# A change to a kernel

A Trainium2 kernel in raw Bass. Each change is traced through the code before it is run; then its result is given, and at the end why.

## The inputs

From the reference program:

~~~python
kernel_name = 'mk_macaron_d1_jaxref_r4_be4fd2'
~~~

The reference program's inputs, by name, type and shape:

~~~text
L0_attn_x: float32 [2, 4096, 256]
L0_attn_Wq: float32 [256, 256]
L0_attn_Wk: float32 [256, 256]
L0_attn_Wv: float32 [256, 256]
L0_attn_Wb: float32 [256, 4]
L0_attn_conv_q_w: float32 [256, 1, 4]
L0_attn_conv_k_w: float32 [256, 1, 4]
L0_attn_conv_v_w: float32 [256, 1, 4]
L0_attn_rms_w: float32 [64]
L0_attn_Wo: float32 [256, 256]
L0_ffn_gate_w: float32 [256, 8]
L0_ffn_w1: float32 [8, 256, 128]
L0_ffn_w2: float32 [8, 128, 256]
L0_ffn_w3: float32 [8, 256, 128]
~~~

## The kernel

This version passes the check below. Parts that the changes do not touch are left out, as marked.

~~~python
from contextlib import ExitStack
import concourse.bass as bass
from concourse import mybir
P = 128
B, L, DM = 2, 4096, 256
NT = B * L // P
KC = DM // P
E, HF = 8, 128
TPB = 4
TB = TPB * P
H, D, KW = 4, 64, 4
PR = H // 2
NB = NT // TPB
GB = 8
NG = NT // GB
NTP = NT + E
# ... lines 17 to 24 stand in the diff
F32R = mybir.dt.float32r
I32 = mybir.dt.int32
# ... lines 27 to 29 left out
def wait(eng, sem, value):
    if not (isinstance(value, int) and value <= 0):
        eng.wait_ge(sem, value)
def pass_by(eng, passed):
    eng.sem_inc(passed, 1)
# ... lines 35 to 42 left out
class Kept:
    def __init__(self, ctx, nc):
        def sb(n, shape, dt=F32):
            return ctx.enter_context(nc.sbuf_tensor(n, shape, dt))
# ... lines 47 to 53 left out
        self.ends = sb("ends", [P, 2, E])
    def semaphore(self, n):
# ... lines 56 to 61 left out
class Fresh:
    def __init__(self, wq, wk, wv, wb, cq, ck, cv, rms_w, wo, gate_w, w1, w2, w3):
# ... lines 64 to 70 stand in the diff
            return ctx.enter_context(nc.sbuf_tensor(f"{name}_{n}", shape, dt))
        def sem(n):
            return kept.semaphore(f"{name}_{n}")
        def sems(n, k):
            return [sem(f"{n}{j}") for j in range(k)]
        ident = kept.ident
# ... lines 77 to 80 left out
        before = sb("before", [P, P])
        ones = sb("ones", [P, P])
        rank = sb("rank", [P, E])
        zero = sb("zero", [P, ROW])
        first_row = sb("first_row", [P, 2, E])
        tile_no = sb("tile_no", [P, 2, NTP])
        tile_row = sb("tile_row", [P, 2, NTP])
# ... lines 88 to 90 left out
        tab = sb("tab", [P, 2, NTL], I32)
        xb = sb("xb", [P, 4, GB, ROW])
        stats = sb("stats", [P, GB, 6])
        mv = sb("mv", [P, 4, GB, 2])
        var_eps = sb("var_eps", [P, GB])
        rstd = sb("rstd", [P, 4, GB])
        xn = sb("xn", [P, 3, GB, DM])
# ... lines 98 to 117 left out
        slot = sb("slot", [P, 2, GB])
# ... lines 119 to 121 left out
        ntile = sb("ntile", [P, 2, 2 * E])
        end1 = sb("end1", [P, 2, 2 * E])
        end2 = sb("end2", [P, 2, 2 * E])
        end4 = sb("end4", [P, 2, 2 * E])
        skip = sb("skip", [P, 2, E - 1])
# ... lines 127 to 136 stand in the diff
        to = sb("to", [P, 8, TPB], I32)
        sil = xn[:, 0, 0:2].rearrange("p j d -> p (j d)").rearrange("p (j h) -> p j h", j=TPB)
        hid = xn[:, 0, 2:6].rearrange("p j d -> p (j d)").rearrange("p (k j h) -> p k j h", k=2, j=TPB)
        hhi = sb("hhi", [P, 2, TB], F32R)
        hlo = sb("hlo", [P, 2, TB], F32R)
        if first_stage:
            astage = flat[:, 6 * TPB * DM:8 * TPB * DM].rearrange("p (j c d) -> p j c d", j=4, c=KC)
# ... lines 144 to 152 left out
        yb = pt("yb", [P, TPB, DM])
# ... lines 154 to 156 left out
        x_loaded = sems("x_loaded", 4)
        consts, cleared, id_set = sem("consts"), sem("cleared"), sem("id_set")
        g_loaded, w_loaded, w_hi, w_lo = (sem(n) for n in ("g_loaded", "w_loaded", "w_hi", "w_lo"))
        stats_part, stats_ready, rstd_part, rstd_ready, xn_ready = (sem(n) for n in (
            "stats_part", "stats_ready", "rstd_part", "rstd_ready", "xn_ready"))
        xT_done, xT_ready, lg_done, lg_read = (sem(n) for n in ("xT_done", "xT_ready", "lg_done", "lg_read"))
        pick, mask_ready, exp_ready, pos_done = (sem(n) for n in ("pick", "mask_ready", "exp_ready", "pos_done"))
        scl_part, scl_ready, row_part, row_made = (sem(n) for n in ("scl_part", "scl_ready", "row_part", "row_made"))
# ... lines 165 to 187 stand in the diff
        def table_row(k, which, engine, most):
            _, got = nc.values_load_multi_w_load_instructions(
                tab[0:1, which, TPB * k:TPB * (k + 1)], engines=[engine], min_val=0, max_val=most,
                skip_runtime_bounds_check_because="the table holds sums of at most seven ones, and rows of the lists")
            return got
        @block.sync
        def _(sp):
            def load_x(m):
# ... lines 196 to 204 stand in the diff
                sp.dma_start(bstage[:], fresh.wb.rearrange("(c p) n -> p c n", p=P)).then_inc(attn_loaded, 16)
                for j, w in enumerate((fresh.ck, fresh.cv, fresh.cq)):
                    sp.dma_start(kept.taps[:, j], w.rearrange("(r p) o k -> p r (o k)", p=P)).then_inc(attn_loaded, 16)
                for h in range(2):
                    sp.dma_start(rms2[h * D:(h + 1) * D, :], fresh.rms_w.rearrange("(d o) -> d o", o=1))\
                      .then_inc(attn_loaded, 16)
            if first_stage:
                load_x(0)
                sp.dma_start(gws[:], fresh.gate_w.rearrange("(c p) e -> p c e", p=P)).then_inc(g_loaded, 16)
                for m in range(1, 4):
                    load_x(m)
            for q in range(KC):
                for h, w in enumerate((fresh.w1, fresh.w3)):
                    sp.dma_start(stage[:, :, q, h * HF:(h + 1) * HF],
                                 w.rearrange("e (c p) h -> c p e h", p=P)[q]).then_inc(w_loaded, 16)
            sp.dma_start(stage[:, :, 2, :], fresh.w2.rearrange("e h d -> h e d")).then_inc(w_loaded, 16)
            if first_stage:
                for m in range(4, NG):
                    load_x(m)
            sp.wait_ge(tab_ready, 1)
# ... lines 225 to 237 stand in the diff
            sp.wait_ge(w_lo, E)
            for k in range(NST):
# ... lines 240 to 245 stand in the diff
        def _(pe):
            def turn_tokens(m, h):
                if h == 0:
                    pe.wait_ge(xn_ready, m + 1)
                wait(pe, xT_ready, 2 * (m - 1) + h + 1)
                for j in range(TPB):
                    for q in range(KC):
                        last = pe.transpose(both[:, h, q, j * P:(j + 1) * P],
                                            xn[:, m % 3, TPB * h + j, q * P:(q + 1) * P], ident[:])
# ... lines 255 to 266 left out
            def positions(m):
                pe.wait_ge(consts, CONSTS)
# ... lines 269 to 300 left out
            def turn_hidden(k):
                pe.wait_ge(hid_ready, k + 1)
                if k == 0 and first_stage:
                    pe.wait_ge(lg_read, 2 * NG)
                wait(pe, hhi_ready, k)
                wait(pe, hlo_ready, k)
                for j in range(TPB):
                    last = pe.transpose(ht[:, j * P:(j + 1) * P], hid[:, k % 2, j, :], ident[:])
                last.then_inc(hT_done, 1)
# ... lines 310 to 316 stand in the diff
                                         ws[:, bass.ds(experts[j], 1), a, 2].rearrange("p o d -> p (o d)"),
                                         start=(j % 2 == 0 and t == 0), stop=(t == 2), skip_group_check=True)
                last.then_inc(down_done, 1)
            if first_stage:
# ... lines 321 to 334 left out
            pe.wait_ge(tab_ready, 3)
# ... lines 336 to 351 left out
        def _(dve):
# ... lines 353 to 415 left out
            def row_ends(m):
                factors, addends = (xb[:, m % 4, :, DM + 1 + n:DM + 5:2] for n in range(2))
                dve.tensor_copy(xb[:, m % 4, :, DM], goal[:, GB * m:GB * (m + 1)]).then_inc(row_made, 1)
                dve.wait_ge(scl_ready, m + 1)
                dve.tensor_tensor(factors, scl[:].rearrange("p r j -> p j r"),
                                  rstd[:, m % 4].unsqueeze(2).broadcast_to([P, GB, 2]), ALU.mult).then_inc(row_made, 1)
# ... lines 422 to 424 left out
            def places(m):
                n = ROWS * m
                dve.wait_ge(pos_done, m + 1)
                dve.tensor_tensor(row[:], pos[:, 0:2 * GB * E].rearrange("p (r j e) -> p r j e", r=2, e=E),
                                  nextrow[:, m % 2].unsqueeze(2).broadcast_to([P, 2, GB, E]), ALU.add).then_inc(row_part, 1)
                dve.tensor_tensor(nextrow[:, (m + 1) % 2], nextrow[:, m % 2],
                                  pos[:, 2 * GB * E:2 * (GB + 1) * E].rearrange("p (r e) -> p r e", r=2), ALU.add)\
                   .then_inc(row_part, 1)
                dve.wait_ge(row_part, n + 2)
                dve.tensor_tensor(chosen[:], choice, row[:], ALU.mult).then_inc(row_part, 1)
                dve.wait_ge(row_part, n + 3)
                dve.tensor_reduce(slot[:], chosen[:], AX.X, ALU.add).then_inc(row_part, 1)
# ... lines 437 to 442 stand in the diff
                    dve.wait_ge(row_part, ROWS * NG)
                dve.tensor_copy(fill[:], end.rearrange("p r e -> p (r e)")).then_inc(tab_ready, 1)
                dve.tensor_tensor(count[:], end, first_row[:], ALU.subtract).then_inc(table, 1)
                dve.wait_ge(table, 1)
                dve.tensor_scalar(count_i[:], count[:], P - 1.0, None, ALU.add).then_inc(table, 1)
                dve.wait_ge(table, 2)
                dve.tensor_scalar(count_i[:], count_i[:], 7, None, ALU.arith_shift_right).then_inc(table, 1)
                dve.wait_ge(table, 3)
                dve.tensor_copy(ntile[:, :, E:], count_i[:]).then_inc(table, 1)
                dve.wait_ge(table, 4)
                dve.tensor_scalar(skip[:], ntile[:, :, E:2 * E - 1], -float(P), float(REGION), ALU.mult, ALU.add)\
                   .then_inc(table, 1)
                dve.tensor_tensor(end1[:, :, E:], ntile[:, :, E:], ntile[:, :, E - 1:2 * E - 1], ALU.add).then_inc(table, 1)
                dve.wait_ge(table, 6)
                dve.tensor_tensor(end2[:, :, E:], end1[:, :, E:], end1[:, :, E - 2:2 * E - 2], ALU.add).then_inc(table, 1)
                dve.wait_ge(table, 7)
                dve.tensor_tensor(end4[:, :, E:], end2[:, :, E:], end2[:, :, E - 4:2 * E - 4], ALU.add).then_inc(table, 1)
                dve.wait_ge(table, 8)
                shape = [P, 2, NTP, E - 1]
                dve.tensor_tensor(past, tile_no[:].unsqueeze(3).broadcast_to(shape),
                                  end4[:, :, E:2 * E - 1].unsqueeze(2).broadcast_to(shape), ALU.is_ge).then_inc(table, 1)
                dve.wait_ge(table, 9)
                dve.tensor_tensor(skipped, past, skip[:].unsqueeze(2).broadcast_to(shape), ALU.mult)\
                   .then_inc(table, 1)
                dve.tensor_reduce(expert[:], past, AX.X, ALU.add).then_inc(table, 1)
                dve.wait_ge(table, 11)
# ... lines 469 to 484 stand in the diff
                dve.tensor_tensor(xlo[:, k % 2], tr, xhi[:, k % 2].bitcast(F32), ALU.subtract).then_inc(xlo_ready, 1)
            def hidden(k):
                dve.wait_ge(sil_ready, k + 1)
                wait(dve, hT_done, k - 1)
                dve.tensor_tensor(hid[:, k % 2], hp[:, :, HF:], sil, ALU.mult).then_inc(hid_ready, 1)
            def low_hidden(k):
# ... lines 491 to 503 stand in the diff
                    dve.tensor_scalar(astage[:, 3], astage[:, 3], rms2[:, 0:1], None, ALU.mult).then_inc(attn_scaled, 1)
                else:
                    dve.wait_ge(attn_hi, k - 10)
                    hi, lo, raw = attention_sets[k - 11]
                    dve.tensor_tensor(lo, raw, hi.bitcast(F32), ALU.subtract).then_inc(attn_lo, 1)
            if first_stage:
# ... lines 510 to 516 left out
            dve.wait_ge(cleared, 8 if first_stage else 4)
            dve.wait_ge(consts, CONSTS)
# ... lines 519 to 540 left out
            low_part(0)
            goals(1)
# ... lines 543 to 556 stand in the diff
                act.wait_ge(xT_done, 2 * m + h + 1)
                wait(act, lg_done, 2 * (m - 1) + h + 1)
                act.activation(xT[:, h], both[:, h], ACT.Copy).then_inc(xT_ready, 1)
            def exps(m):
                act.wait_ge(pick, PICK * m + 5)
# ... lines 562 to 564 left out
            def split_high(e):
                if e == 0:
                    act.wait_ge(w_loaded, 16 * 5)
                act.activation(ws[:, e, 0], stage[:, e], ACT.Copy).then_inc(w_hi, 1)
            def scaled(k):
                act.wait_ge(row_loaded[k % 5], 16 * TPB * (k // 5 + 1))
# ... lines 571 to 579 left out
            def high_part(k):
                act.wait_ge(tr_done, k + 1)
                wait(act, up_done, k - 1)
                act.activation(xhi[:, k % 2], tr, ACT.Copy).then_inc(xhi_ready, 1)
# ... lines 584 to 586 left out
                act.activation(sil, hp[:, :, 0:HF], ACT.Silu).then_inc(sil_ready, 1)
            def high_hidden(k):
# ... lines 589 to 598 stand in the diff
                hi, _, raw = attention_sets[k - 11]
                act.activation(hi, raw, ACT.Copy).then_inc(attn_hi, 1)
            if first_stage:
# ... lines 602 to 616 left out
            high_part(0)
            scaled(2)
# ... lines 619 to 626 stand in the diff
                if k + 3 < NST:
# ... lines 628 to 634 stand in the diff
                pool.wait_ge(stats_ready, m + 1)
                wait(pool, row_made, 3 * (m - 3))
                pool.tensor_scalar(var_eps[:], mv[:, m % 4, :, 1], EPS, None, ALU.add).then_inc(rstd_part, 1)
                pool.wait_ge(rstd_part, m + 2)
                pool.tensor_tensor(rstd[:, m % 4], var_eps[:], mhalf[:], ALU.pow).then_inc(rstd_ready, 1)
            def scatter(m):
                pool.wait_ge(row_part, ROWS * (m + 1))
                pool.wait_ge(row_made, 3 * (m + 1))
                for r in range(2):
                    for j in range(GB):
                        pool.indirect_dma_start(
                            out=xrows, out_offset=bass.IndirectOffsetOnAxis(ap=slots[:, m % 2, r, j:j + 1], axis=0),
                            in_=xb[:, m % 4, j, :], in_offset=None).then_inc(scattered[m % 4], 16)
                        if m == 0 and r == 0 and j == 3:
# ... lines 649 to 665 stand in the diff
                pool.wait_ge(id_set, 1)
                pool.affine_select(out=ident[:], in_=ident[:], compare_op=ALU.not_equal, fill=1.0, base=0,
                                   pattern=[[-1, P]], channel_multiplier=1).then_inc(id_set, 1)
                inverse_std(0)
                pool.memset(before[:], 1.0).then_inc(consts, 1)
                pool.wait_ge(consts, 1)
                pool.affine_select(out=before[:], in_=before[:], compare_op=ALU.is_ge, fill=0.0, base=-1,
                                   pattern=[[1, P]], channel_multiplier=-1).then_inc(consts, 1)
                pool.memset(ones[:], 1.0).then_inc(consts, 1)
                inverse_std(1)
                pool.iota(rank[:], [[-1, E]], base=E, channel_multiplier=0, allow_small_or_imprecise_dtypes=True)\
                    .then_inc(consts, 1)
                pool.iota(nextrow[:, 0].rearrange("p r e -> p (r e)"), [[REGION, 2 * E]], base=0, channel_multiplier=0,
                          allow_small_or_imprecise_dtypes=True).then_inc(consts, 1)
                pool.iota(goal[:], [[P, NT]], base=0, channel_multiplier=1,
                          allow_small_or_imprecise_dtypes=True).then_inc(consts, 1)
            pool.iota(first_row[:].rearrange("p r e -> p (r e)"), [[REGION, 2 * E]], base=0, channel_multiplier=0,
                      allow_small_or_imprecise_dtypes=True).then_inc(consts, 1)
            pool.iota(tile_no[:], [[0, 2], [1, NTP]], base=0, channel_multiplier=0, allow_small_or_imprecise_dtypes=True)\
                .then_inc(consts, 1)
            for r in range(2):
# ... lines 687 to 694 stand in the diff
                    scatter(m)
                    if m + 3 < NG:
# ... lines 697 to 703 stand in the diff
    NBK = P // SB
    BP = NBK * 2 * H
    NQ = 9
    with ctx:
        def sb(n, shape, dt=F32):
            return ctx.enter_context(nc.sbuf_tensor(f"{name}_{n}", shape, dt))
        def sem(n):
            return kept.semaphore(f"{name}_{n}")
        def sems(n, k):
            return [sem(f"{n}{j}") for j in range(k)]
        wqkv, wbs, wos, taps, ident = kept.wqkv, kept.wbs, kept.wos, kept.taps, kept.ident
        below = sb("below", [P, P])
        upto = sb("upto", [P, P])
        same16 = sb("same16", [P, P])
        same32 = sb("same32", [P, P])
# ... lines 719 to 726 stand in the diff
        rstd = sb("rstd", [P, 2])
        xn = sb("xn", [P, 2, DM])
# ... lines 729 to 774 left out
        xres = sb("xres", [P, 2, 2, DM])
        gws = sb("gws", [P, KC, E])
        colsum = sb("colsum", [P, E])
        before = sb("before", [P, P])
# ... lines 779 to 808 left out
        slot = sb("slot", [P, 2, GB])
        slots = sb("slots", [P, 2, GB], I32)
        xg = sb("xg", [P, GB, ROW])
# ... lines 812 to 814 left out
        tp = pt("tp", [P, 2, 512])
        sc = pt("sc", [P, 2, 512])
# ... lines 817 to 823 stand in the diff
             "stats_part", "stats_ready", "rstd_part", "rstd_ready", "xn_ready", "xT_done", "xhi_ready", "xlo_ready",
             "qkv_done", "beta_done", "hist_ready", "raw_ready", "tap0_ready", "conv_step", "bth_ready", "bT_done",
             "beta_ready", "silu_ready", "kx_ready", "turned", "sq_ready", "ss_ready", "ktok_ready", "kn_ready",
             "rk_ready", "cc_ready", "vtok_ready", "vn_ready"))
        gram_done, gram_read, tx_done, tx_ready, u64_done, tc_ready = (
            sems(n, 2) for n in ("gram_done", "gram_read", "tx_done", "tx_ready", "u64_done", "tc_ready"))
        blocks_out, blocks_in, solve_step, inv_out, r16_ready, tc_part = (sem(n) for n in (
            "blocks_out", "blocks_in", "solve_step", "inv_out", "r16_ready", "tc_part"))
        (n16_ready, n32_ready, x16_done, x16_ready, u16_done, r32_first, r32_ready, r32b_ready, t32_done, x32_done, i32_ready, x32_ready,
         u32_done, tu_part, tu_ready) = (sem(n) for n in (
             "n16_ready", "n32_ready", "x16_done", "x16_ready", "u16_done", "r32_first", "r32_ready", "r32b_ready", "t32_done", "x32_done",
             "i32_ready", "x32_ready", "u32_done", "tu_part", "tu_ready"))
        passed = sem("passed")
        ks_done, r_ready, mid_done, mid_ready, ds_done, s_ready = (
            sems(n, 2) for n in ("ks_done", "r_ready", "mid_done", "mid_ready", "ds_done", "s_ready"))
        osum_ready = sem("osum_ready")
        (o_done, osq_ready, oms_ready, ovar_part, og_ready, on_ready, oT_done, othi_ready, otlo_ready, y_done,
         y_read, res_loaded, stored) = (sem(n) for n in (
             "o_done", "osq_ready", "oms_ready", "ovar_part", "og_ready", "on_ready", "oT_done", "othi_ready",
             "otlo_ready", "y_done", "y_read", "res_loaded", "stored"))
        g_set, g_loaded, colsum_done, colsum_ready = (sem(n) for n in ("g_set", "g_loaded", "colsum_done", "colsum_ready"))
        (gT_done, gT_ready, glg_done, glg_read, gstats_part, gmv_ready, gvar_ready, grstd_ready, gnorm_part, gpick,
         gmask_ready, gexp_ready, gscl_part, gscl_ready, gpos_done, grow_part, grow_made, xg_loaded, gscattered) = (
            sem(n) for n in ("gT_done", "gT_ready", "glg_done", "glg_read", "gstats_part", "gmv_ready", "gvar_ready",
                             "grstd_ready", "gnorm_part", "gpick", "gmask_ready", "gexp_ready", "gscl_part",
                             "gscl_ready", "gpos_done", "grow_part", "grow_made", "xg_loaded", "gscattered"))
# ... lines 850 to 863 stand in the diff
        def steps_of(eng, body):
            def go(i, c, f, g, t, s, u, v):
# ... lines 866 to 876 left out
            for c in range(4):
                go(NS // 4 - 1, c, c < 1, c < 2, c < 3, True, True, True)
            go(NS // 4, 0, False, False, False, False, True, True)
            for c in range(1, 3):
                go(NS // 4, c, False, False, False, False, False, True)
        @block.sync
        def _(sp):
# ... lines 884 to 900 stand in the diff
                sp.dma_start(o_v[m], xres[:, par % 2]).then_inc(stored, 16)
            def load_batch(v):
                n = v[0]
                hold(stored, 64 * (n + 1))
                hold(gscattered, 16 * 2 * GB * n)
                for s in range(2):
                    sp.dma_start(xg[:, s:GB:2, 0:DM], x2_v[n, s]).then_inc(xg_loaded, 16)
# ... lines 908 to 915 left out
            def take_blocks(g):
# ... lines 917 to 919 left out
                sp.dma_start(small[:], n_dram.rearrange("b g r c -> (b g) r c")).then_inc(blocks_in, 16)
            def collect_inverses(g):
# ... lines 922 to 926 left out
                sp.dma_start(r_dram.rearrange("r b g c -> (b g) r c"), inv[:, 1]).then_inc(inv_out, 16)
                hold(r32_first, m)
                hold(r32_ready, m)
                hold(inv_out, 32 * (m + 1))
                for i in range(4):
                    sp.dma_start(r16b[32 * i + SB:32 * (i + 1), i], r_dram[:, 2 * i + 1].rearrange("r g c -> r (g c)"))\
                      .then_inc(r16_ready, 16)
                sp.dma_start(i16[:].rearrange("p i t -> p (i t)").rearrange("p (i t) -> p i t", t=SB)[:, 0:32:10],
                             i_dram[0:NBK:2].rearrange("b g r c -> (g r) b c")).then_inc(r16_ready, 16)
# ... lines 936 to 946 stand in the diff
                    take_blocks(g)
                if s:
                    store_result(s)
                if v and v[1] == 1:
# ... lines 951 to 957 stand in the diff
            hold(gscattered, 16 * 2 * NT)
        @block.tensor
        def _(pe):
            def x_turn(f):
                m = f[0]
                pe.wait_ge(xn_ready, m + 1)
# ... lines 964 to 1198 left out
            def body(f, g, t, s, u, v):
# ... lines 1200 to 1250 left out
                if t and isinstance(t[0], int) and t[0] == 0:
                    column_sums()
            steps_of(pe, body)
        @block.vector
# ... lines 1255 to 1264 stand in the diff
                    last = dve.bn_aggr(mv[:, s, :], stats[:, s, :])
                last.then_inc(stats_ready, 1)
            def norm_in(f):
                m, par, turn = f
# ... lines 1269 to 1275 stand in the diff
                m = f[0]
                dve.wait_ge(xhi_ready, m + 1)
# ... lines 1278 to 1503 left out
            def gate_row_ends(v):
# ... lines 1505 to 1509 left out
                dve.tensor_scalar(xg[:, :, DM], xg[:, :, DM], 4.0 * P, None, ALU.add).then_inc(grow_made, 1)
# ... lines 1511 to 1515 left out
            def gate_places(v):
# ... lines 1517 to 1519 left out
                wait(dve, grow_part, ROWS * n)
                dve.tensor_tensor(row[:], sc[:, 1, 2 * E:a].rearrange("p (r j e) -> p r j e", r=2, e=E),
                                  kept.ends[:].unsqueeze(2).broadcast_to([P, 2, GB, E]), ALU.add).then_inc(grow_part, 1)
                dve.wait_ge(grow_part, ROWS * n + 1)
                dve.tensor_tensor(kept.ends[:], kept.ends[:], sc[:, 1, a:b].rearrange("p (r e) -> p r e", r=2), ALU.add)\
                   .then_inc(grow_part, 1)
                dve.wait_ge(grow_part, ROWS * n + 2)
                dve.tensor_tensor(chosen[:], choice, row[:], ALU.mult).then_inc(grow_part, 1)
                dve.wait_ge(grow_part, ROWS * n + 3)
                dve.tensor_reduce(slot[:], chosen[:], AX.X, ALU.add).then_inc(grow_part, 1)
# ... lines 1530 to 1535 stand in the diff
            def clear_buffers():
                for s in range(2):
                    dve.memset(state[:, s], 0.0).then_inc(s_ready[s], 1)
                for buf in (mid, r16b, i16, i32, tu, r32b):
# ... lines 1540 to 1552 stand in the diff
            dve.wait_ge(zeroed, 1)
            def body(f, g, t, s, u, v):
                more = f and not (isinstance(f[0], int) and f[0] + 1 >= NS)
                if g:
                    if isinstance(g[0], int) and g[0] == 0:
# ... lines 1558 to 1571 left out
                    gate_sums(v)
                if u:
# ... lines 1574 to 1581 stand in the diff
                    norm_stats(after(f))
                if t:
# ... lines 1584 to 1626 left out
                if t and isinstance(t[0], int) and t[0] == 0:
                    column_sums_out()
            steps_of(dve, body)
        @block.scalar
# ... lines 1631 to 1641 stand in the diff
                wait(act, qkv_done, 3 * m)
                act.activation(xhi[:].rearrange("p c t -> p (c t)"), fr[:, 0, :], ACT.Copy).then_inc(xhi_ready, 1)
            def raw_out(f, j):
# ... lines 1645 to 1647 left out
                act.activation(raw[:, j].rearrange("p r s t -> p (r s) t")[:, :, KW - 1:],
                               fr[:, (2, 0, 1)[j], :].rearrange("p (g t) -> p g t", t=P), ACT.Copy).then_inc(raw_ready, 1)
# ... lines 1650 to 1658 left out
            def beta_tanh(f):
# ... lines 1660 to 1662 left out
                act.activation(bth[:], fr[0:H, 1, 0:2 * P], ACT.Tanh, scale=0.5).then_inc(bth_ready, 1)
# ... lines 1664 to 1758 left out
            def body(f, g, t, s, u, v):
                more = f and not (isinstance(f[0], int) and f[0] + 1 >= NS)
# ... lines 1761 to 1803 left out
        def _(pool):
# ... lines 1805 to 1809 left out
            def select(view, pattern, base, mult, op=ALU.is_ge, fill=0.0):
                link(pool.affine_select(out=view, in_=view, compare_op=op, fill=fill, base=base, pattern=pattern,
                                        channel_multiplier=mult))
# ... lines 1813 to 1868 left out
            pool.iota(kept.ends[:].rearrange("p r e -> p (r e)"), [[REGION, 2 * E]], base=0, channel_multiplier=0,
                      allow_small_or_imprecise_dtypes=True).then_inc(g_set, 1)
            pool.iota(xg[:].rearrange("p (c s) d -> p c s d", s=2)[:, :, :, DM], [[P, 4], [L, 2]], base=-4 * P,
                      channel_multiplier=1, allow_small_or_imprecise_dtypes=True).then_inc(g_set, 1)
# ... lines 1873 to 1908 left out
            def out_factor(st):
# ... lines 1910 to 1916 left out
                pool.tensor_tensor(osum[:], ovar[:], oeps[:], ALU.add).then_inc(osum_ready, 1)
# ... lines 1918 to 1921 left out
            def body(f, g, t, s, u, v):
                more = f and not (isinstance(f[0], int) and f[0] + 1 >= NS)
# ... lines 1924 to 1935 left out
                if v and v[1] != 1:
                    last = isinstance(v[0], int) and v[0] == NS // 4 - 1
                    gate_scatter(v, range(16) if last else {2: range(4), 3: range(4, 10), 0: range(10, 16)}[v[1]])
            steps_of(pool, body)
# ... lines 1940 to 1959 stand in the diff
def kernel(**inputs):
# ... lines 1961 to 1976 left out
~~~

## The check

Each version is built for the chip and then run in the instruction-level simulator with its race detector on. The run must end, and the outputs must be finite and agree with the reference within bounds. A version can fail by a data race, a semaphore race, a deadlock, NaN or inf, wrong values, a read of memory that it has not written, or a refusal by the build. The simulator fills memory that was never written with NaN and refuses most reads of bytes that still belong to an earlier tile.

## Change 1, to the kernel above

~~~diff
--- before.py
+++ after.py
@@ -17,8 +17,8 @@
 NTL = 2 * NTP
 NSP = NTP // TPB
 NST = 2 * NSP
-REGION = B * L + (E + 1) * P
-ROW = DM + 5
+REGION = B * L + 2 * P
+ROW = DM + 6
 NROWS = 2 * E * REGION
 EPS = 1e-5
 F32 = mybir.dt.float32
@@ -64,7 +64,7 @@
         self.wq, self.wk, self.wv, self.wb, self.wo, self.rms_w = wq, wk, wv, wb, wo, rms_w
         self.cq, self.ck, self.cv = cq, ck, cv
         self.gate_w, self.w1, self.w2, self.w3 = gate_w, w1, w2, w3
-def ffn(nc, name, src, xrows, sums, others_of, kept, fresh, first_stage):
+def ffn(nc, name, src, xrows, partial, sums, kept, fresh, first_stage):
     ctx = ExitStack()
     with ctx:
         def sb(n, shape, dt=F32):
@@ -127,10 +127,12 @@
         past, skipped = (xT[:].rearrange("p h c t -> p (h c t)")[:, n * NTL * (E - 1):(n + 1) * NTL * (E - 1)]
                          .rearrange("p (r t e) -> p r t e", r=2, e=E - 1) for n in range(2))
         rows = sb("rows", [P, 2, NTP])
+        last_row = sb("last_row", [P, 2])
         expert = sb("expert", [P, 2, NTP])
         xin = raw_w[:, 0:5 * TPB * ROW].rearrange("p (k j d) -> p k j d", k=5, j=TPB)
         flat = xb[:].rearrange("p k j d -> p (k j d)")
         ys = flat[:, 0:4 * TPB * DM].rearrange("p (k j d) -> p k j d", k=4, j=TPB)
+        parts = flat[:, 6 * TPB * DM:8 * TPB * DM].rearrange("p (k j d) -> p k j d", k=2, j=TPB)
         xs = flat[:, 4 * TPB * DM:6 * TPB * DM].rearrange("p (k j d) -> p k j d", k=2, j=TPB)
         xhi = sb("xhi", [P, 2, KC, TB], F32R)
         xlo = sb("xlo", [P, 2, KC, TB], F32R)
@@ -165,23 +167,19 @@
         scattered = sems("scattered", 4)
         table, tab_ready, filled = (sem(n) for n in ("table", "tab_ready", "filled"))
         row_loaded, stored, xs_ready = sems("row_loaded", 5), sems("stored", 4), sem("xs_ready")
+        part_loaded = sems("part_loaded", 2)
         (to_ready, tr_done, xhi_ready, xlo_ready, up_done, sil_ready, hid_ready, hT_done, hhi_ready, hlo_ready,
-         down_done, y_first, y_second) = (sem(n) for n in (
+         down_done, y_ready) = (sem(n) for n in (
              "to_ready", "tr_done", "xhi_ready", "xlo_ready", "up_done", "sil_ready", "hid_ready", "hT_done",
-             "hhi_ready", "hlo_ready", "down_done", "y_first", "y_second"))
+             "hhi_ready", "hlo_ready", "down_done", "y_ready"))
         if first_stage:
             attn_loaded, attn_scaled, attn_hi, attn_lo = (sem(n) for n in (
                 "attn_loaded", "attn_scaled", "attn_hi", "attn_lo"))
-        PICK, ROWS = 11, 5
-        CONSTS = 12 if first_stage else 6
+        PICK, ROWS = 11, 6
+        CONSTS = 13 if first_stage else 7
         TERMS = [(0, 0), (0, 1), (1, 0)]
         x_v = src.rearrange("(n j p) d -> n p j d", j=GB, p=P)
         block = ctx.enter_context(nc.Block())
-        def wait_results(eng, n):
-            if n <= NSP:
-                wait(eng, y_first, n)
-            else:
-                eng.wait_ge(y_second, n - NSP)
         def wait_scattered(eng):
             for b in range(4):
                 eng.wait_ge(scattered[b], 16 * 2 * GB * (NG // 4))
@@ -196,9 +194,19 @@
                 wait(sp, scattered[m % 4], 16 * 2 * GB * (m // 4))
                 sp.dma_start(xb[:, m % 4, :, 0:DM], x_v[m]).then_inc(x_loaded[m % 4], 16)
             def load_rows(k):
-                wait_results(sp, k - 4)
+                wait(sp, y_ready, k - 4)
                 for j, r in enumerate(table_row(k, 1, mybir.EngineType.SP, NROWS - P)):
                     sp.dma_start(xin[:, k % 5, j], xrows[bass.ds(r, P)]).then_inc(row_loaded[k % 5], 16)
+            def load_parts(k):
+                if k == NSP:
+                    for b in range(4):
+                        sp.wait_ge(stored[b], 16 * TPB * ((NSP + 3 - b) // 4))
+                    if first_stage:
+                        sp.wait_ge(attn_lo, 5)
+                elif k > NSP + 1:
+                    sp.wait_ge(y_ready, k - 1)
+                for j, r in enumerate(table_row(k, 1, mybir.EngineType.SP, NROWS - P)):
+                    sp.dma_start(parts[:, k % 2, j], partial[bass.ds(r, P)]).then_inc(part_loaded[k % 2], 16)
             def load_attention_weights():
                 for j, w in enumerate((fresh.wk, fresh.wv, fresh.wq, fresh.wo)):
                     sp.dma_start(astage[:, j], w.rearrange("(c p) n -> p c n", p=P)).then_inc(attn_loaded, 16)
@@ -225,13 +233,16 @@
             for r in range(2):
                 _, ends = nc.values_load_multi_w_load_instructions(
                     fill[0:1, r * E:(r + 1) * E], engines=[mybir.EngineType.SP], min_val=0,
-                    max_val=NROWS - (E + 1) * P,
+                    max_val=NROWS - 2 * P,
                     skip_runtime_bounds_check_because="a list's end lies in its own part of the rows")
                 for e in range(E):
-                    n = 1 if e < E - 1 else 1 + E
+                    n = 1 if e < E - 1 else 2
                     sp.dma_start(xrows[bass.ds(ends[e], n * P)].rearrange("(n p) d -> p n d", p=P),
                                  zero[:].unsqueeze(1).broadcast_to([P, n, ROW])).then_inc(filled, 16)
-            sp.wait_ge(filled, 16 * 2 * E)
+                    if r == 1:
+                        sp.dma_start(partial[bass.ds(ends[e], n * P)].rearrange("(n p) d -> p n d", p=P),
+                                     zero[:, 0:DM].unsqueeze(1).broadcast_to([P, n, DM])).then_inc(filled, 16)
+            sp.wait_ge(filled, 16 * 3 * E)
             sp.wait_ge(tab_ready, 3)
             if first_stage:
                 wait_scattered(sp)
@@ -240,6 +251,10 @@
                 load_rows(k)
                 if first_stage and k == 4:
                     load_attention_weights()
+                if k - 3 >= NSP:
+                    load_parts(k - 3)
+            for k in range(NST - 3, NST):
+                load_parts(k)
             for b in range(4):
                 sp.wait_ge(stored[b], 16 * TPB * ((NST + 3 - b) // 4))
         @block.tensor
@@ -310,7 +325,7 @@
             def down(k, experts):
                 pe.wait_ge(hhi_ready, k + 1)
                 pe.wait_ge(hlo_ready, k + 1)
-                wait_results(pe, k)
+                wait(pe, y_ready, k)
                 for j in range(TPB):
                     for t, (a, b) in enumerate(TERMS):
                         last = pe.matmul(yb[:, j, :], (hhi, hlo)[b][:, k % 2, j * P:(j + 1) * P],
@@ -437,6 +452,7 @@
                 dve.wait_ge(row_part, n + 4)
                 wait(dve, scattered[(m - 2) % 4], 16 * 2 * GB * ((m - 2) // 4 + 1))
                 dve.tensor_copy(slots[:, m % 2], slot[:]).then_inc(row_part, 1)
+                dve.tensor_copy(xb[:, m % 4, :, DM + 5], slot[:, 1]).then_inc(row_part, 1)
             def tile_table():
                 end = nextrow[:, NG % 2] if first_stage else kept.ends[:]
                 if first_stage:
@@ -469,16 +485,19 @@
                 dve.tensor_reduce(rows[:], skipped, AX.X, ALU.add).then_inc(table, 1)
                 dve.tensor_copy(tab[:, 0, :], expert[:].rearrange("p r t -> p (r t)")).then_inc(tab_ready, 1)
                 dve.wait_ge(table, 12)
-                dve.tensor_tensor(tab[:, 1, :], tile_row[:].rearrange("p r t -> p (r t)"),
-                                  rows[:].rearrange("p r t -> p (r t)"), ALU.add)\
-                   .then_inc(tab_ready, 1)
+                dve.scalar_tensor_tensor(last_row[:], ntile[:, :, 2 * E - 1], float(P), first_row[:, :, E - 1],
+                                         ALU.mult, ALU.add).then_inc(table, 1)
+                dve.tensor_tensor(rows[:], tile_row[:], rows[:], ALU.add).then_inc(table, 1)
+                dve.wait_ge(table, 14)
+                dve.tensor_tensor(tab[:, 1, :].rearrange("p (r t) -> p r t", r=2), rows[:],
+                                  last_row[:].unsqueeze(2).broadcast_to([P, 2, NTP]), ALU.min).then_inc(tab_ready, 1)
             def split_low(e):
                 dve.wait_ge(w_hi, e + 1)
                 dve.tensor_tensor(ws[:, e, 1], stage[:, e], ws[:, e, 0].bitcast(F32), ALU.subtract).then_inc(w_lo, 1)
             def goals(k):
                 dve.wait_ge(row_loaded[k % 5], 16 * TPB * (k // 5 + 1))
                 wait(dve, stored[k % 4], 16 * TPB * (k // 4 - 1))
-                dve.tensor_copy(to[:, k % 8], xin[:, k % 5, :, DM]).then_inc(to_ready, 1)
+                dve.tensor_copy(to[:, k % 8], xin[:, k % 5, :, DM + 5 if k < NSP else DM]).then_inc(to_ready, 1)
             def low_part(k):
                 dve.wait_ge(xhi_ready, k + 1)
                 wait(dve, up_done, k - 1)
@@ -491,13 +510,15 @@
                 dve.wait_ge(hhi_ready, k + 1)
                 wait(dve, down_done, k - 1)
                 dve.tensor_tensor(hlo[:, k % 2], ht[:], hhi[:, k % 2].bitcast(F32), ALU.subtract).then_inc(hlo_ready, 1)
-            def first_results(k):
+            def results(k):
                 dve.wait_ge(down_done, k + 1)
                 if k == 0 and first_stage:
                     wait_scattered(dve)
                 wait(dve, stored[k % 4], 16 * TPB * (k // 4))
-                dve.scalar_tensor_tensor(ys[:, k % 4], yb[:], 0.5, xin[:, k % 5, :, 0:DM], ALU.mult, ALU.add)\
-                   .then_inc(y_first, 1)
+                if k >= NSP:
+                    dve.wait_ge(part_loaded[k % 2], 16 * TPB * ((k - NSP) // 2 + 1))
+                so_far = xin[:, k % 5, :, 0:DM] if k < NSP else parts[:, k % 2]
+                dve.scalar_tensor_tensor(ys[:, k % 4], yb[:], 0.5, so_far, ALU.mult, ALU.add).then_inc(y_ready, 1)
             def split_attention_weights(k):
                 if k == 10:
                     dve.wait_ge(attn_loaded, 16 * 10)
@@ -543,14 +564,15 @@
             low_part(1)
             for k in range(NST):
                 hidden(k)
-                if 0 < k <= NSP:
-                    first_results(k - 1)
+                if k > 0:
+                    results(k - 1)
                 low_hidden(k)
                 if k + 2 < NST:
                     goals(k + 2)
                     low_part(k + 2)
                 if first_stage and 10 <= k < 16:
                     split_attention_weights(k)
+            results(NST - 1)
         @block.scalar
         def _(act):
             def turned(m, h):
@@ -589,10 +611,6 @@
                 act.wait_ge(hT_done, k + 1)
                 wait(act, down_done, k - 1)
                 act.activation(hhi[:, k % 2], ht[:], ACT.Copy).then_inc(hhi_ready, 1)
-            def second_results(k):
-                act.wait_ge(down_done, k + 1)
-                wait(act, stored[k % 4], 16 * TPB * (k // 4))
-                act.activation(ys[:, k % 4], yb[:], ACT.Copy, scale=0.5).then_inc(y_second, 1)
             def round_attention_weights(k):
                 act.wait_ge(attn_loaded, 16 * 10)
                 act.wait_ge(attn_scaled, 1)
@@ -619,8 +637,6 @@
             high_part(1)
             for k in range(NST):
                 silu(k)
-                if k > NSP:
-                    second_results(k - 1)
                 high_hidden(k)
                 if k + 2 < NST:
                     high_part(k + 2)
@@ -628,7 +644,6 @@
                     scaled(k + 3)
                 if first_stage and 11 <= k < 16:
                     round_attention_weights(k)
-            second_results(NST - 1)
         @block.gpsimd
         def _(pool):
             def inverse_std(m):
@@ -649,17 +664,13 @@
                             inverse_std(2)
             def put(k):
                 pool.wait_ge(to_ready, k + 1)
-                wait_results(pool, k + 1)
-                adds = k >= NSP and others_of is None
-                if adds and k == NSP:
-                    for b in range(4):
-                        pool.wait_ge(stored[b], 16 * TPB * ((NSP + 3 - b) // 4))
+                pool.wait_ge(y_ready, k + 1)
                 for j in range(TPB):
                     pool.indirect_dma_start(
-                        out=sums if k < NSP or adds else others_of,
+                        out=partial if k < NSP else sums,
                         out_offset=bass.IndirectOffsetOnAxis(ap=to[:, k % 8, j:j + 1], axis=0),
-                        in_=ys[:, k % 4, j, :], in_offset=None, compute_op=ALU.add if adds else ALU.bypass,
-                        bounds_check=B * L - 1, oob_is_err=False).then_inc(stored[k % 4], 16)
+                        in_=ys[:, k % 4, j, :], in_offset=None,
+                        bounds_check=(NROWS if k < NSP else B * L) - 1, oob_is_err=False).then_inc(stored[k % 4], 16)
             if first_stage:
                 pool.memset(mhalf[:], -0.5).then_inc(rstd_part, 1)
                 pool.memset(ident[:], 0.0).then_inc(id_set, 1)
@@ -687,8 +698,10 @@
                 pool.iota(tile_row[:, r], [[P, NTP]], base=r * E * REGION, channel_multiplier=0,
                           allow_small_or_imprecise_dtypes=True).then_inc(consts, 1)
             pool.memset(zero[:], 0.0).then_inc(consts, 1)
-            pool.wait_ge(consts, CONSTS - 1)
+            pool.wait_ge(consts, CONSTS - 2)
             pool.iota(zero[:, DM:DM + 1], [[1, 1]], base=B * L, channel_multiplier=1,
+                      allow_small_or_imprecise_dtypes=True).then_inc(consts, 1)
+            pool.iota(zero[:, DM + 5:DM + 6], [[1, 1]], base=NROWS, channel_multiplier=1,
                       allow_small_or_imprecise_dtypes=True).then_inc(consts, 1)
             if first_stage:
                 for m in range(NG):
@@ -697,7 +710,7 @@
                         inverse_std(m + 3)
             for k in range(NST):
                 put(k)
-def attention(nc, name, src, others_of, mid_x, dst, xrows, n_dram, i_dram, r_dram, kept, fresh):
+def attention(nc, name, src, dst, xrows, n_dram, i_dram, r_dram, kept, fresh):
     ctx = ExitStack()
     NS = L // P
     SB = 16
@@ -719,8 +732,7 @@
         odd_even = sb("odd_even", [P, 2])
         eye = sb("eye", [BP, SB, SB])
         powers = sb("powers", [P, 2, 2 * H])
-        xin = sb("xin", [P, 4, 2, DM])
-        yin = sb("yin", [P, 2, 2, DM])
+        xin = sb("xin", [P, 2, 2, DM])
         stats = sb("stats", [P, 2, 6])
         mv = sb("mv", [P, 2, 2])
         var_eps = sb("var_eps", [P, 2])
@@ -817,7 +829,6 @@
         ob = pt("ob", [P, 512])
         mask_step, masks, zeroed = (sem(n) for n in ("mask_step", "masks", "zeroed"))
         x_loaded = sems("x_loaded", 2)
-        x_ready, x_stored = (sem(n) for n in ("x_ready", "x_stored"))
         (stats_part, stats_ready, rstd_part, rstd_ready, xn_ready, xT_done, xhi_ready, xlo_ready, qkv_done,
          beta_done, hist_ready, raw_ready, tap0_ready, conv_step, bth_ready, bT_done, beta_ready, silu_ready,
          kx_ready, turned, sq_ready, ss_ready, ktok_ready, kn_ready, rk_ready, cc_ready, vtok_ready, vn_ready) = (sem(n) for n in (
@@ -850,14 +861,12 @@
         block = ctx.enter_context(nc.Block())
         x_v = src.rearrange("(s n p) d -> n p s d", s=2, p=P)
         x2_v = dst.rearrange("(s n c p) d -> n s p c d", s=2, c=4, p=P)
-        y_v = others_of.rearrange("(s n p) d -> n p s d", s=2, p=P)
-        mid_v = mid_x.rearrange("(s n p) d -> n p s d", s=2, p=P)
         o_v = dst.rearrange("(s n p) d -> n p s d", s=2, p=P)
         TERMS = [(0, 0), (0, 1), (1, 0)]
         SOLVE = 2 * SB - 2
         R16 = 16 * 6
         ZEROED = 10
-        NORM, PICK, ROWS = 4, 13, 5
+        NORM, PICK, ROWS = 4, 13, 6
         def after(f):
             m, par, turn = f
             return m + 1, (par + 1) % 4, turn + par % 2
@@ -884,17 +893,12 @@
             def hold(sem, value):
                 wait(sp, sem, value)
                 pass_by(sp, passed)
-            def store_x(f):
-                m, par, _ = f
-                hold(x_ready, m + 1)
-                sp.dma_start(mid_v[m], xin[:, par]).then_inc(x_stored, 16)
             def load_residual(st):
                 m, par, _ = st
                 hold(stored, 16 * (m - 1))
                 hold(gT_done, m - 1)
                 hold(gmv_ready, m - 1)
-                hold(x_stored, 16 * (m + 1))
-                sp.dma_start(xres[:, par % 2], mid_v[m]).then_inc(res_loaded, 16)
+                sp.dma_start(xres[:, par % 2], x_v[m]).then_inc(res_loaded, 16)
             def store_result(st):
                 m, par, _ = st
                 hold(y_read, m + 1)
@@ -936,11 +940,8 @@
                 sp.dma_start(r16[:].rearrange("p g c -> p (g c)"), r_dram.rearrange("r b g c -> b r (g c)"))\
                   .then_inc(r16_ready, 16)
             def body(f, g, t, s, u, v):
-                more = f and not (isinstance(f[0], int) and f[0] + 1 >= NS)
                 if g:
                     spread_blocks(g)
-                if more:
-                    store_x(after(f))
                 if s:
                     load_residual(s)
                 if g:
@@ -951,7 +952,6 @@
                     load_batch(v)
                 if g:
                     collect_inverses(g)
-            store_x((0, 0, 0))
             sp.dma_start(gws[:], fresh.gate_w.rearrange("(c p) e -> p c e", p=P)).then_inc(g_loaded, 16)
             steps_of(sp, body)
             hold(stored, 16 * NS)
@@ -1255,10 +1255,11 @@
         def _(dve):
             def norm_stats(f):
                 m, par, turn = f
-                dve.wait_ge(x_ready, m + 1)
+                dve.wait_ge(x_loaded[par % 2], 16 * (turn + 1))
                 wait(dve, xn_ready, m)
-                for s in range(2):
-                    dve.bn_stats(stats[:, s, :], xin[:, par, s, :]).then_inc(stats_part, 1)
+                pass_by(dve, passed)
+                for s in range(2):
+                    dve.bn_stats(stats[:, s, :], xin[:, par % 2, s, :]).then_inc(stats_part, 1)
                 dve.wait_ge(stats_part, 2 * (m + 1))
                 pass_by(dve, passed)
                 for s in range(2):
@@ -1269,7 +1270,7 @@
                 dve.wait_ge(rstd_ready, m + 1)
                 wait(dve, xT_done, m)
                 for s in range(2):
-                    last = dve.tensor_scalar(xn[:, s, :], xin[:, par, s, :], mv[:, s, 0:1], rstd[:, s:s + 1],
+                    last = dve.tensor_scalar(xn[:, s, :], xin[:, par % 2, s, :], mv[:, s, 0:1], rstd[:, s:s + 1],
                                              ALU.subtract, ALU.mult)
                 last.then_inc(xn_ready, 1)
             def x_low(f):
@@ -1530,6 +1531,7 @@
                 dve.wait_ge(grow_part, ROWS * n + 4)
                 wait(dve, gscattered, 16 * 2 * GB * n)
                 dve.tensor_copy(slots[:], slot[:]).then_inc(grow_part, 1)
+                dve.tensor_copy(xg[:, :, DM + 5], slot[:, 1]).then_inc(grow_part, 1)
             def column_sums_out():
                 dve.wait_ge(colsum_done, 1)
                 dve.tensor_copy(colsum[:], sc[:, 1, 0:E]).then_inc(colsum_ready, 1)
@@ -1540,13 +1542,6 @@
                     dve.memset(buf[:], 0.0).then_inc(zeroed, 1)
                 for buf in (picked, upto2, upto4, upto8):
                     dve.memset(buf[:, :, 0:GB], 0.0).then_inc(zeroed, 1)
-            def add_experts(f):
-                m, par, turn = f
-                dve.wait_ge(x_loaded[par % 2], 32 * (turn + 1))
-                wait(dve, x_ready, m)
-                pass_by(dve, passed)
-                dve.tensor_tensor(xin[:, par], xin[:, par], yin[:, par % 2], ALU.add).then_inc(x_ready, 1)
-            add_experts((0, 0, 0))
             norm_stats((0, 0, 0))
             norm_in((0, 0, 0))
             dve.memset(raw[:], 0.0).then_inc(zeroed, 1)
@@ -1574,8 +1569,6 @@
                     gate_stats(u)
                 if s:
                     out_norm(s)
-                if more:
-                    add_experts(after(f))
                 if t:
                     first_out16(t)
                 if more:
@@ -1631,11 +1624,9 @@
         def _(act):
             def load_x(f):
                 m, par, _ = f
-                wait(act, x_stored, 16 * (m - 3))
-                wait(act, x_ready, m - 1)
+                wait(act, xn_ready, m - 1)
                 pass_by(act, passed)
-                act.dma_start(xin[:, par], x_v[m]).then_inc(x_loaded[par % 2], 16)
-                act.dma_start(yin[:, par % 2], y_v[m]).then_inc(x_loaded[par % 2], 16)
+                act.dma_start(xin[:, par % 2], x_v[m]).then_inc(x_loaded[par % 2], 16)
             def x_high(f):
                 m = f[0]
                 act.wait_ge(xT_done, m + 1)
@@ -1940,20 +1931,19 @@
 def build(nc, x, wq, wk, wv, wb, cq, ck, cv, rms_w, wo, gate_w, w1, w2, w3, out):
     def dram(n, shape):
         return nc.dram_tensor(n, shape, F32, kind="Internal").ap()
-    first_sums, second_results = dram("first_sums", [B * L, DM]), dram("second_results", [B * L, DM])
     x1, x2 = dram("x_after_first", [B * L, DM]), dram("x_after_attention", [B * L, DM])
-    xrows = dram("rows_in", [NROWS, ROW])
+    xrows, partial = dram("rows_in", [NROWS, ROW]), dram("partial_sums", [NROWS, DM])
     n_dram, i_dram = dram("small_blocks", [8, 8, 16, 16]), dram("small_inverses", [8, 8, 16, 16])
     r_dram = dram("small_inverses_turned", [16, 8, 8, 16])
     fresh = Fresh(wq, wk, wv, wb, cq, ck, cv, rms_w, wo, gate_w, w1, w2, w3)
     flat_x, flat_out = x.rearrange("b l d -> (b l) d"), out.rearrange("b l d -> (b l) d")
     with ExitStack() as ctx:
         kept = Kept(ctx, nc)
-        ffn(nc, "ffn1", flat_x, xrows, first_sums, second_results, kept, fresh, True)
+        ffn(nc, "ffn1", flat_x, xrows, partial, x1, kept, fresh, True)
         kept.clear_semaphores()
-        attention(nc, "attn", first_sums, second_results, x1, x2, xrows, n_dram, i_dram, r_dram, kept, fresh)
+        attention(nc, "attn", x1, x2, xrows, n_dram, i_dram, r_dram, kept, fresh)
         kept.clear_semaphores()
-        ffn(nc, "ffn2", x2, xrows, flat_out, None, kept, fresh, False)
+        ffn(nc, "ffn2", x2, xrows, partial, flat_out, kept, fresh, False)
 _INS = ["L0_attn_x", "L0_attn_Wq", "L0_attn_Wk", "L0_attn_Wv", "L0_attn_Wb", "L0_attn_conv_q_w", "L0_attn_conv_k_w",
         "L0_attn_conv_v_w", "L0_attn_rms_w", "L0_attn_Wo", "L0_ffn_gate_w", "L0_ffn_w1", "L0_ffn_w2", "L0_ffn_w3"]
 _OUTS = [((B, L, DM), "float32")]
~~~

### Trace

1. The diff, in order.
 - Constants: REGION = 8192 + 256 = 8448, ROW = 262, NROWS = 16·8448 = 135168.
 - `ffn` signature: `partial` replaces `others_of`.
 - Buffers: `last_row` [P,2]; `parts` on `flat[6·TPB·DM : 8·TPB·DM]`.
 - Semaphores: `part_loaded` (2) and `y_ready` replace `y_first`/`y_second`; ROWS 6, CONSTS 13/7.
 - SP: `load_rows` wait, new `load_parts`, fill of `partial`, `filled` target, loop tail.
 - PE: `down` waits `y_ready`. DVE: a sixth `places` op, the clamp in `tile_table`, `goals` column, `results`.
 - ACT: `second_results` removed. Pool: `put` targets, one more `zero` iota.
 - Attention: `xin` two buffers, `yin`/`x_ready`/`x_stored`/`mid_x` removed, ROWS 6, `xg` column DM+5.
 - `build`: DRAM `partial` [NROWS, DM].

2. Does the smaller REGION hold a list and its padding? NTP = 72, NSP = 18, NST = 36. A list has at most 8192 rows; the last expert's fill is `n = 2`, so it ends at most at 8192 + 256 = 8448 = REGION. Other experts fill 128 rows. Their last tile ends at ntile·128, at most end + 127. The register bound `NROWS - 2 * P` equals the last region's start plus 8192. Nothing overruns.

3. Where do unused tiles read? `last_row` = 128·ntile[7] + first_row[7], and `ALU.min` sends every later tile there. That tile ends at ntile·128 + 128 ≤ end + 255, inside the two-tile fill. Its maximum is NROWS − 256, under `NROWS - P`. Valid tiles lie below it because regions ascend. The reads stay on written bytes.

4. `table` counts: count 1, add 2, shift 3, ntile 4, skip 5, end1 6, end2 7, end4 8, past 9, skipped 10, expert 11, rows 12. After `wait_ge(table, 12)`, `last_row` makes 13 and the `rows` update 14; `wait_ge(table, 14)` precedes the min that reads both. Shapes are [P,2] and [P,2,72]; `first_row` comes from Pool under `consts`. `tab_ready` is still 1, 2, 3. All the new reads are waited for.

5. `consts`: the second stage has first_row 1, tile_no 1, tile_row 2, zero 1 = 5 = CONSTS − 2, then two iotas = 7. The first stage adds before 2, ones, rank, nextrow, goal = 6, so 11 and then 13. Both iotas follow the memset's wait and touch different columns. The counts agree.

6. Column DM+5 of `xb`. `places(m)` makes six `row_part` increments: row, nextrow, chosen, slot, slots, column. `slot` is awaited with `n + 4` before both copies. `scatter` waits `ROWS * (m + 1)`, so it cannot send a row before the column lands. Could scatter m−4 still read this buffer? `places(m-2)` waited for scatter m−4 through `scattered[(m - 2) % 4]` of its own trip, and the load of x into the buffer also waited for it. Loads write only 0:DM. `factors` stops at DM+5 exclusive, so it does not touch the new column. Closed.

7. `xg` has the same column. `wait(dve, gscattered, 16 * 2 * GB * n)` stands before the copies, and `grow_part` gives six increments. The wait in `gate_scatter` is on omitted lines; nothing printed contradicts ROWS there.

8. `partial` contents. For k < 18, `to` takes DM+5, the token's row in its second list. Each token occurs once in the first lists, so every real row of the second lists is written once. Padding carries NROWS + p, beyond `bounds_check` NROWS − 1, and is dropped. Padding rows of second-list tiles are zeroed by the r == 1 fill, at addresses disjoint from real rows. `filled`: 8 + 16 = 24 DMAs = 3E. So `load_parts` meets no unwritten row.
 - Are these indices exact in fp32? 135295 is below 2^24; yes.

9. DRAM ordering. `load_parts(18)` waits stored[0..3] at 16·4·(5, 5, 4, 4): k = 0,4,8,12,16; 1,5,9,13,17; 2,6,10,14; 3,7,11,15. That is every first-half scatter. Could a later put meet these counts instead? Put 18 needs `y_ready` 19, hence results(18), hence part 18. No. Here each wait is for the full total of its DMAs, and that means landed data, as the Trainium skill's DMA page states of a DMA's full 16.

10. `parts` in SBUF. flat has 4·8·262 = 8384 elements; parts ends at 8192. ys ends at 4096, xs at 6144. In the first stage the bytes are `astage`; the SP wait `attn_lo, 5` is met by `split_attention_weights` k = 11..15 on DVE, and each lo follows the matching `attn_hi`. Earlier `xb` use is behind `wait_scattered(sp)`. Slot reuse: k = 20 waits `y_ready` 19, so results(18) has finished; k = 19 is a fresh slot. `part_loaded`: k = 18 needs 64 on [0], k = 19 64 on [1], k = 20 128 on [0], and DMA 20 starts only after results(18). No mixed increments.

11. Does SP hang? Trip 21 issues rows 21 after `y_ready` 17, then waits for stored through k = 17. results(17) runs in DVE trip 18 after hidden(18); rows up to 21 have been issued, and `scaled(21)` is the ACT lookahead then. Put 17 follows `y_ready` 18. results(18), trip 19, then gets its part. In steady state, load_rows(k) waits `y_ready` k−4 and load_parts(k−3) the same value; results(k−5) needed part k−5, issued in trip k−2. At the end, load_parts(33), (34), (35) wait 32, 33, 34, each produced by the preceding result, and `results(NST - 1)` follows the loop. No cycle appears in the printed lines.

12. `yb`: only DVE reads it now; `down(k)` waits `y_ready` k, the read of results(k−1). `ys[:, k % 4]` waits stored for k−4. `xin[:, k % 5]`: `y_ready` k−4 covers results(k−5), and goals(k−5) stands earlier on DVE, a strict FIFO according to the Trainium skill's TensorE page. `results` reads one PSUM tensor and one SBUF tensor, which is legal.

13. Attention input. `after` gives (par, turn): 0,0; 1,0; 2,1; 3,1; 0,2. `x_loaded[par % 2]` at 16·(turn + 1) matches one DMA per step. load_x(m) waits `xn_ready` m−1, which is norm_in(m−2), the last reader of that buffer. `load_residual` reads `x_v`, i.e. x1, written entirely in the preceding block, so no store wait is needed. The call sites of `load_x` are omitted. A call two steps ahead would wait on the previous step's norm_in; the printed lines do not fix the distance.

14. Space. ffn grows by 128 + 4 + 8 bytes plus xin's 5·4·2·2 = 80 inside `raw_w` (5220 to 5240 elements); the stage view alone needs 8·3·256 = 6144 on those bytes if it is the same buffer, a declaration left out. Attention loses 8 KiB. Semaphores: ffn +1, attention −2.

15. Forecast. The riskiest access is `load_parts` reading rows of `partial` by register; the four `stored` waits, `filled` and the clamp close it. Residual risk lies in omitted lines: the distance of `load_x`, `gate_scatter`'s wait and the size of `raw_w`. No printed line leads to a failure, so a pass is expected.

Verdict before the run: it passes the check (chance of passing: 84 in 100).

### Result

The version passed the check. It also gave the right result on a Trainium2 chip.

## Why change 1 passed

A near version produced NaN or inf:

~~~text
NonfiniteError: partial_sums has 6144 nan elements, 18.75%
~~~

From that version to this one:

~~~diff
--- before.py
+++ after.py
@@ -18,5 +18,5 @@
 NSP = NTP // TPB
 NST = 2 * NSP
-REGION = B * L + (E + 1) * P
+REGION = B * L + 2 * P
 ROW = DM + 6
 NROWS = 2 * E * REGION
@@ -128,4 +128,5 @@
                          .rearrange("p (r t e) -> p r t e", r=2, e=E - 1) for n in range(2))
         rows = sb("rows", [P, 2, NTP])
+        last_row = sb("last_row", [P, 2])
         expert = sb("expert", [P, 2, NTP])
         xin = raw_w[:, 0:5 * TPB * ROW].rearrange("p (k j d) -> p k j d", k=5, j=TPB)
@@ -233,11 +234,14 @@
                 _, ends = nc.values_load_multi_w_load_instructions(
                     fill[0:1, r * E:(r + 1) * E], engines=[mybir.EngineType.SP], min_val=0,
-                    max_val=NROWS - (E + 1) * P,
+                    max_val=NROWS - 2 * P,
                     skip_runtime_bounds_check_because="a list's end lies in its own part of the rows")
                 for e in range(E):
-                    n = 1 if e < E - 1 else 1 + E
+                    n = 1 if e < E - 1 else 2
                     sp.dma_start(xrows[bass.ds(ends[e], n * P)].rearrange("(n p) d -> p n d", p=P),
                                  zero[:].unsqueeze(1).broadcast_to([P, n, ROW])).then_inc(filled, 16)
-            sp.wait_ge(filled, 16 * 2 * E)
+                    if r == 1:
+                        sp.dma_start(partial[bass.ds(ends[e], n * P)].rearrange("(n p) d -> p n d", p=P),
+                                     zero[:, 0:DM].unsqueeze(1).broadcast_to([P, n, DM])).then_inc(filled, 16)
+            sp.wait_ge(filled, 16 * 3 * E)
             sp.wait_ge(tab_ready, 3)
             if first_stage:
@@ -482,7 +486,10 @@
                 dve.tensor_copy(tab[:, 0, :], expert[:].rearrange("p r t -> p (r t)")).then_inc(tab_ready, 1)
                 dve.wait_ge(table, 12)
-                dve.tensor_tensor(tab[:, 1, :], tile_row[:].rearrange("p r t -> p (r t)"),
-                                  rows[:].rearrange("p r t -> p (r t)"), ALU.add)\
-                   .then_inc(tab_ready, 1)
+                dve.scalar_tensor_tensor(last_row[:], ntile[:, :, 2 * E - 1], float(P), first_row[:, :, E - 1],
+                                         ALU.mult, ALU.add).then_inc(table, 1)
+                dve.tensor_tensor(rows[:], tile_row[:], rows[:], ALU.add).then_inc(table, 1)
+                dve.wait_ge(table, 14)
+                dve.tensor_tensor(tab[:, 1, :].rearrange("p (r t) -> p r t", r=2), rows[:],
+                                  last_row[:].unsqueeze(2).broadcast_to([P, 2, NTP]), ALU.min).then_inc(tab_ready, 1)
             def split_low(e):
                 dve.wait_ge(w_hi, e + 1)
~~~

The weakest point is `partial`, a new DRAM buffer that is read in whole tiles but written row by row. `put(k)` for `k < NSP` scatters only real tokens. Padding carries an index of NROWS or more in column DM+5, and `bounds_check` drops it. `load_parts` then reads 128 rows at a time, padding included. Within one `ffn` call those rows get bytes only from `if r == 1:` with `sp.dma_start(partial[bass.ds(ends[e], n * P)]...`, which SP awaits through `16 * 3 * E`.

The near version lacks that DMA and waits only for `16 * 2 * E`. Its message fits: 6144 elements at 18.75% means 32768 in all, which is one tile of 128 by 256, and 6144 / 256 = 24 whole rows. Likely that is the tail of a list whose last tile has 104 real rows; the message does not name the tile.

The near version also lacks the `ALU.min` with `last_row`, so its unused tiles could lie past every written row of `partial`; in `xrows` its fill of `1 + E` tiles reaches them. With the clamp, an unused tile ends by end + 255, inside the two-tile fill. No run of the clamp without the fill, or of the reverse, is shown.

The deciding rule, that unwritten memory holds NaN, is stated in the check.

The trace in hindsight. The forecast was right. Step 8 decided it: scattered rows plus the `r == 1` fill cover every row that is read; step 3 adds the clamp that keeps unused tiles inside the fill.

Step 14 has one false figure: "Attention loses 8 KiB". Dropping `yin` and half of `xin` frees 8192 bytes per partition, but `xg` grows by 8·4 = 32, so the net is 8160. Its "5·4·2·2 = 80" has the right total, but the plain reading is 5·4 = 20 floats of 4 bytes.

Steps 7, 13 and 14 rested partly on left-out lines: the wait in `gate_scatter`, the call distance of `load_x`, the size of `raw_w`. The pass settles all three for the simulator and the build; the chip's right result shows no harm there in that run.

To carry over. When a change adds a DRAM buffer filled by an indirect scatter that drops padding and then read by whole tiles, check that padding rows and the tiles of unused table entries are also written, and awaited, before the first read.
